# A change to a kernel

A Trainium2 kernel in Tile for eight cores. Each change is traced through the code before it is run; then its result is given, and at the end why.

## The reference

~~~python
import numpy as np
import jax
import jax.numpy as jnp
def _softmax(x, axis=-1):
    return jax.nn.softmax(x, axis=axis)
def _gelu(x):
    return jax.nn.gelu(x, approximate=True)
def _silu(x):
    return jax.nn.silu(x)
def _sigmoid(x):
    return jax.nn.sigmoid(x)
def _layernorm(x, axis=-1, eps=1e-05):
    m = jnp.mean(x, axis=axis, keepdims=True)
    v = jnp.var(x, axis=axis, keepdims=True)
    return (x - m) / jnp.sqrt(v + eps)
def _scatter_add(tgt, idx, src, axis=0):
    return tgt.at[idx].add(src)
def _segment_sum(src, seg, n):
    return jax.ops.segment_sum(src, seg, n)
kernel_name = 'mk_prb_d1_jaxref_r4_eef77a'
def setup_float32(seed: int=0):
    np.random.seed(seed)
    _w = jnp.asarray
    def _L0_attn_setup():
        import jax, jax.numpy as jnp
        import numpy as np
        B, T, D, H = (2, 512, 256, 16)
        DH = D // H
        ROPE_BASE = 10000.0
        def _rope(Xh, cos, sin):
            x0 = Xh[..., 0::2]
            x1 = Xh[..., 1::2]
            r0 = cos * x0 - sin * x1
            r1 = sin * x0 + cos * x1
            return jnp.stack((r0, r1), axis=-1).reshape(Xh.shape)
        key = jax.random.key(0)
        ks = jax.random.split(key, 5)
        s = 1.0 / np.sqrt(D)
        return {'X': jax.random.normal(ks[0], (B, T, D), dtype=jnp.float32), 'W_q': jax.random.normal(ks[1], (D, D), dtype=jnp.float32) * s, 'W_k': jax.random.normal(ks[2], (D, D), dtype=jnp.float32) * s, 'W_v': jax.random.normal(ks[3], (D, D), dtype=jnp.float32) * s, 'W_o': jax.random.normal(ks[4], (D, D), dtype=jnp.float32) * s}
    _L0_attn_in = _L0_attn_setup()
    def _L0_ffn_setup():
        import jax, jax.numpy as jnp
        import numpy as np
        FP8_E4M3_MAX = 448.0
        def fake_quant_fp8(t):
            amax = jnp.max(jnp.abs(t))
            scale = FP8_E4M3_MAX / jnp.maximum(amax, 1e-12)
            q = (t * scale).astype(jnp.float8_e4m3fn).astype(jnp.float32)
            return q / scale
        key = jax.random.key(0)
        k1, k2, k3 = jax.random.split(key, 3)
        d_in, d_out = (256, 256)
        x = jax.random.normal(k1, (4, 2048, d_in), dtype=jnp.float32)
        weight = jax.random.normal(k2, (d_out, d_in), dtype=jnp.float32) * (1.0 / np.sqrt(d_in))
        bias = jax.random.normal(k3, (d_out,), dtype=jnp.float32) * 0.01
        return {'x': x, 'weight': weight, 'bias': bias}
    _L0_ffn_in = _L0_ffn_setup()
    _d = {'L0_attn_X': _L0_attn_in['X'], 'L0_attn_W_q': _L0_attn_in['W_q'], 'L0_attn_W_k': _L0_attn_in['W_k'], 'L0_attn_W_v': _L0_attn_in['W_v'], 'L0_attn_W_o': _L0_attn_in['W_o'], 'L0_ffn_weight': _L0_ffn_in['weight'], 'L0_ffn_bias': _L0_ffn_in['bias']}
    _x0 = _d['L0_attn_X']
    _d['L0_attn_X'] = jax.random.normal(jax.random.fold_in(jax.random.key(0), 1), (8, 512, 256), dtype=_x0.dtype)
    del _x0
    return _d
def reference_float32(L0_attn_X, L0_attn_W_q, L0_attn_W_k, L0_attn_W_v, L0_attn_W_o, L0_ffn_weight, L0_ffn_bias):
    def _L0_attn_ref(X, W_q, W_k, W_v, W_o):
        import jax, jax.numpy as jnp
        import numpy as np
        B, T, D, H = (2, 512, 256, 16)
        DH = D // H
        ROPE_BASE = 10000.0
        def _rope(Xh, cos, sin):
            x0 = Xh[..., 0::2]
            x1 = Xh[..., 1::2]
            r0 = cos * x0 - sin * x1
            r1 = sin * x0 + cos * x1
            return jnp.stack((r0, r1), axis=-1).reshape(Xh.shape)
        b, t, d = X.shape
        Q = X @ W_q.T
        K = X @ W_k.T
        V = X @ W_v.T
        Qh = Q.reshape(b, t, H, DH).transpose(0, 2, 1, 3)
        Kh = K.reshape(b, t, H, DH).transpose(0, 2, 1, 3)
        Vh = V.reshape(b, t, H, DH).transpose(0, 2, 1, 3)
        theta = ROPE_BASE ** (-2.0 * jnp.arange(DH // 2, dtype=jnp.float32) / DH)
        pos = jnp.arange(t, dtype=jnp.float32)
        angles = pos[:, None] * theta[None, :]
        cos = jnp.cos(angles).astype(Qh.dtype)
        sin = jnp.sin(angles).astype(Qh.dtype)
        Qr = _rope(Qh, cos, sin)
        Kr = _rope(Kh, cos, sin)
        scores = jnp.einsum('bhqd,bhkd->bhqk', Qr, Kr) * DH ** (-0.5)
        causal = jnp.triu(jnp.ones((t, t), dtype=bool), 1)
        neg = jnp.finfo(scores.dtype).min
        scores = jnp.where(causal[None, None], neg, scores)
        pattern = jax.nn.softmax(scores, axis=-1)
        heads = jnp.einsum('bhqk,bhkd->bhqd', pattern, Vh)
        out = heads.transpose(0, 2, 1, 3).reshape(b, t, d)
        return out @ W_o.T
    def _L0_ffn_ref(x, weight, bias):
        import jax, jax.numpy as jnp
        import numpy as np
        FP8_E4M3_MAX = 448.0
        def fake_quant_fp8(t):
            amax = jnp.max(jnp.abs(t))
            scale = FP8_E4M3_MAX / jnp.maximum(amax, 1e-12)
            q = (t * scale).astype(jnp.float8_e4m3fn).astype(jnp.float32)
            return q / scale
        xq = fake_quant_fp8(x)
        wq = fake_quant_fp8(weight)
        return jnp.einsum('bsd,od->bso', xq, wq) + bias
    x = L0_attn_X
    xn = _layernorm(x, axis=-1)
    x = x + _L0_attn_ref(xn, L0_attn_W_q, L0_attn_W_k, L0_attn_W_v, L0_attn_W_o) + _L0_ffn_ref(xn, L0_ffn_weight, L0_ffn_bias)
    return x
_drawn_inputs = setup_float32
def setup_float32(seed=0):
    import zlib
    import numpy as np
    out = dict(_drawn_inputs(seed))
    spreads = {}
    factors = {'L0_ffn_bias': 8.0}
    for name, (base, spread) in spreads.items():
        noise = np.random.default_rng([zlib.crc32(name.encode()), seed]).standard_normal(out[name].shape)
        drawn = base * np.exp(spread * noise) if base else spread * noise
        out[name] = jnp.asarray(drawn.astype(out[name].dtype))
    for name, factor in factors.items():
        out[name] = (out[name] * factor).astype(out[name].dtype)
    return out
def setup_inputs():
    return {k: jnp.asarray(v).astype(jnp.bfloat16) for k, v in setup_float32(0).items()}
def reference(**inputs):
    out = reference_float32(**{k: v.astype(jnp.float32) for k, v in inputs.items()})
    return jax.tree.map(lambda v: v.astype(jnp.bfloat16), out)
~~~

## The kernel

This version passes the check below. Parts that the changes do not touch are left out, as marked.

~~~python
import ml_dtypes
import numpy as np
import concourse.bass as bass
from concourse import mybir
from concourse.libnrt import PhysicalAddress, get_dma_mask_from_physical, logical_to_physical_core_id
BF = mybir.dt.bfloat16
F32 = mybir.dt.float32
I32 = mybir.dt.int32
I16 = mybir.dt.int16
ALU = mybir.AluOpType
ACT = mybir.ActivationFunctionType
AX = mybir.AxisListType
ENG = mybir.EngineType
P = 128
# ... lines 15 to 23 stand in the diff
        "L0_attn_X": (chip, None, None),
        "L0_attn_W_v": (chip, None),
        "L0_attn_W_o": (chip, None),
        "L0_ffn_weight": (chip, None),
    }
def _constants():
    ident = np.eye(P, dtype=np.float32)
    spread = np.zeros((P, 256), np.float32)
    for h in range(8):
        for d in range(DH):
            spread[16 * h + d, 32 * h + d] = 1.0
            spread[16 * h + (d ^ 1), 32 * h + 16 + d] = 1.0
    theta = 10000.0 ** (-2.0 * np.arange(DH // 2, dtype=np.float64) / DH)
    ang = np.arange(T, dtype=np.float64)[None, :] * theta[:, None]
    cos, sin = np.cos(ang), np.sin(ang)
    table = np.zeros((P, T), np.float32)
    for h in range(4):
        for d in range(DH):
            table[32 * h + d] = cos[d // 2]
            table[32 * h + 16 + d] = sin[d // 2] * (-1.0 if d % 2 == 0 else 1.0)
    pairsum = np.zeros((P, P), np.float32)
    for r in range(P):
# ... lines 46 to 79 stand in the diff
    x_d, out_d = ins["L0_attn_X"], outs[0]
    consts_d = nc.inline_tensor(_constants(), name="kconsts")
    with (
# ... lines 83 to 86 left out
        tc.psum_pool(name="po", bufs=1) as po,
        tc.manual_schedule(engines={ENG.PE, ENG.Activation, ENG.DVE, ENG.Pool, ENG.SP}),
    ):
# ... lines 90 to 96 stand in the diff
        src = {"q": ins["L0_attn_W_q"], "k": ins["L0_attn_W_k"]}
        def load_w(eng, n):
            eng.dma_start(out=wsb[n][:], in_=src[n].rearrange("(a p) d -> p a d", p=P))
# ... lines 100 to 102 left out
                in_=x_d[0, 256 * h : 256 * h + 256, :].rearrange("(j p) d -> p j d", p=P),
            )
        load_x(0)
# ... lines 106 to 112 stand in the diff
            nc.sync.dma_start(out=wst[32 * i : 32 * i + 32, :], in_=ins[n][:, :])
# ... lines 114 to 120 stand in the diff
        ones2 = sbt([2, P], F32, "ones2")
        epst = sbt([P, 1], F32, "epst")
        st6 = sbt([P, 4, 6], F32, "st6")
# ... lines 124 to 127 left out
        xn = sbt([P, 4, D], BF, "xn")
        xn32 = sbt([P, 4, D], F32, "xn32")
        xnT = sbt([P, 2, T], BF, "xnT")
        wkT, wqT = sbt([P, 2, 512], BF, "wkT"), sbt([P, 2, 512], BF, "wqT")
        vo = sbt([P, 2, 64], BF, "vo")
        vo_all = sbt([P, 8, 2, 64], BF, "vo_all")
        wf = sbt([P, 2, 32], BF, "wf")
        wf_all = sbt([P, 8, 2, 32], BF, "wf_all")
        qk = sbt([P, 4, 2, T], BF, "qk")
        qz = sbt([P, 4, 4, T], BF, "qz")
        kd = sbt([P, 4, T], BF, "kd")
        va = sbt([P, 4, NH, 17], BF, "va")
        pts = {
            (ph, p): sbt([P, 2, 384 if ph == 2 else 512], BF, f"pt{ph}_{p}") for ph in (1, 2, 3) for p in range(8)
        }
        am = sbt([P, 2], F32, "am")
        am1 = sbt([2, 1], F32, "am1")
        amall = sbt([2, 8, 1], F32, "amall")
        amg = sbt([2, 1], F32, "amg")
# ... lines 147 to 159 stand in the diff
        ext = sbt([P, 2, 2], F32, "ext")
        safe = sbt([P, 4], F32, "safe")
        votes = sbt([1, 1], F32, "votes")
        votes_all = sbt([1, 8, 1], F32, "votes_all")
        verdict = sbt([1, 1], I32, "verdict")
        on = sbt([P, 4, NH, DH], BF, "on")
        ot = sbt([P, 4, 2, 128], BF, "ot")
        res = [sbt([P, D], BF, f"res{j}") for j in range(4)]
        gath = [sbt([P, 8, D], BF, f"gath{j}") for j in range(4)]
        gath2 = [sbt([P, 8, D], BF, f"gath2_{j}") for j in range(4)]
        bank_a = po.tile([P, 512], F32, name="bank_a")
        bank_b = po.tile([P, 512], F32, name="bank_b")
        acc = {0: bank_a, 1: bank_b, 2: bank_a, (3, 0): bank_b, (3, 1): bank_a}
        nc.vector.memset(zeros[:], 0.0)
        nc.vector.memset(qz[:, 0:2], 0.0)
# ... lines 175 to 178 left out
        nc.gpsimd.memset(wq8[:], 0.0)
        nc.gpsimd.memset(qz[:, 2:4], 0.0)
        nc.gpsimd.memset(va[:, :, :, 16:17], 1.0)
        nc.gpsimd.tensor_copy(identf[:], ident)
        ops = {}
        ps = {}
        def op(name, *args):
            def add(fn):
                ops[name] = lambda: fn(*args)
                return fn
            return add
# ... lines 190 to 195 stand in the diff
            nc.tensor.matmul(bank_a[:, 272 : 272 + n], lhsT=zeros[:, 0:128], rhs=zeros[:, 0:n], start=True, stop=True)
        def ln_ops(h):
            js = slice(2 * h, 2 * h + 2)
            both = (2 * h, 2 * h + 1)
            @op(f"bn{h}")
            def _():
                for j in both:
                    nc.vector.bn_stats(st6[:, j, :], xs[:, j, :])
                for j in both:
                    nc.vector.bn_aggr(mv[:, j, :], st6[:, j, :])
            @op(f"rs{h}")
            def _():
                nc.scalar.activation(lnv[:, js], mv[:, js, 1], ACT.Ln, bias=epst[:])
                nc.scalar.activation(rstd[:, js], lnv[:, js], ACT.Exp, scale=-0.5)
            @op(f"xa{h}")
            def _():
                for j in both:
                    if ENGINE_OF.get(f"xa{h}") == "A":
                        nc.scalar.activation(
                            xn[:, j, :], xs[:, j, :], ACT.Identity, scale=rstd[:, j : j + 1], bias=nmr[:, j : j + 1]
                        )
                    else:
                        nc.vector.tensor_scalar(
                            xn[:, j, :], xs[:, j, :], mv[:, j, 0:1], rstd[:, j : j + 1], ALU.subtract, ALU.mult
                        )
            @op(f"nm{h}")
            def _():
                nc.vector.scalar_tensor_tensor(nmr[:, js], mv[:, js, 0], -1.0, rstd[:, js], ALU.mult, ALU.mult)
            for j in both:
                @op(f"x32{j}", j)
                def _(j):
                    nc.gpsimd.tensor_scalar(
                        xn32[:, j, :], xs[:, j, :], rstd[:, j : j + 1], nmr[:, j : j + 1], ALU.mult, ALU.add
# ... lines 229 to 244 stand in the diff
                t = ps[f"w{n}"] = pst.tile([P, 2, 512], F32, name="ps", tag="st")
                for dt in range(2):
                    for fo in range(2):
                        nc.tensor.matmul(
                            t[:, dt, fo * 256 : fo * 256 + 256],
                            lhsT=wsb[n][:, fo, dt * 128 : dt * 128 + 128], rhs=spread, start=True, stop=True,
                        )
            for e, cs in ((0, slice(0, 128)), (1, slice(128, 512))):
# ... lines 253 to 269 stand in the diff
            gc = slice(g * 128, g * 128 + 128)
            s = f"{g}{h}"
            def proj(out, wt):
                for dt in range(2):
                    nc.tensor.matmul(out, lhsT=wt[:, dt, gc], rhs=xnT[:, dt, ts], start=dt == 0, stop=dt == 1)
            if (g, h) == (0, 0):
                @op("kp00")
                def _():
                    proj(m_tile("kp00", (P, 2, 256))[:, 1, :], wkT)
                @op("kc00")
                def _():
                    nc.vector.tensor_tensor(qk[:, g, 1, ts], ps["kp00"][:, 1, :], tab, ALU.mult)
                @op("qp00")
                def _():
                    proj(m_tile("qp00", (P, 2, 256))[:, 0, :], wqT)
                @op("qm00")
                def _():
                    nc.vector.tensor_tensor(qk[:, g, 0, ts], ps["qp00"][:, 0, :], tab, ALU.mult)
            else:
                @op(f"kp{s}")
                def _():
                    t = m_tile(f"kp{s}", (P, 2, 256))
                    proj(t[:, 1, :], wkT)
                    proj(t[:, 0, :], wqT)
                @op(f"kc{s}")
                def _():
                    nc.vector.tensor_tensor(
                        qk[:, g, :, ts], ps[f"kp{s}"][:], tab.unsqueeze(1).to_broadcast([P, 2, 256]), ALU.mult
                    )
            @op(f"ks{s}")
            def _():
                nc.tensor.matmul(ps[f"kp{s}"][:, 0, :], lhsT=pairsum, rhs=qk[:, g, 1, ts], start=True, stop=True)
# ... lines 302 to 305 left out
        for e, r0 in (("a", 0), ("b", 2)):
            @op(f"qz00{e}", r0, e)
            def _(r0, e):
                for r in (r0, r0 + 1):
                    spread_q(nc.scalar.copy if ENGINE_OF[f"qz00{e}"] == "A" else nc.vector.tensor_copy, slice(0, 1), 0, r)
        for h, g0, g1 in QZ_BATCHES:
            @op(f"dz{h}{g0}", h, g0, g1)
            def _(h, g0, g1):
                for r in range(4):
                    spread_q(nc.sync.dma_start, slice(g0, g1), h, r)
        def v_ops(h):
            @op(f"v{h}")
            def _():
                t = m_tile(f"v{h}", (P, 2, 256))
                for a in range(2):
                    j = 2 * h + a
                    for dt in range(2):
                        nc.tensor.matmul(
                            t[:, a, :], lhsT=xnT[:, dt, j * 128 : j * 128 + 128], rhs=vo_all[:, :, dt, 0:32],
                            start=dt == 0, stop=dt == 1,
                        )
            ops[f"ve{h}"] = lambda: evacuate(
                f"ve{h}", va[:, 2 * h : 2 * h + 2, :, 0:16], ps[f"v{h}"][:].rearrange("p a (h d) -> p a h d", h=NH)
            )
        def attention_ops(ph, pair):
# ... lines 331 to 339 stand in the diff
                for c0, i, q0, n in blocks:
                    for a, h in enumerate(heads):
                        g = h // 4
                        nc.tensor.matmul(
                            t[:, a, c0 : c0 + n],
# ... lines 345 to 350 stand in the diff
            @op(f"m{ph}{pair}")
            def _():
                if ph == 1:
                    dg = pt[:].rearrange("p a (b c) -> p a b c", b=2)[:, :, :, 0:128]
                    pat = [[0, 2], [0, 2], [1, 128]]
                else:
                    dg = pt[:, :, ph * 128 : ph * 128 + 128]
                    pat = [[0, 2], [1, 128]]
# ... lines 359 to 375 stand in the diff
            nc.vector.tensor_reduce(am[64:96, 1:2], wst[64:96, :], AX.X, ALU.max, apply_absolute_value=True)
        @op("ax")
        def _():
            nc.vector.tensor_reduce(am[:, 0:1], xn32[:], AX.XY, ALU.max, apply_absolute_value=True)
        @op("ap")
        def _():
            t = m_tile("ap")
            nc.tensor.matmul(t[0:2, 0:128], lhsT=am[:], rhs=identf[:], start=True, stop=True)
# ... lines 384 to 390 stand in the diff
            nc.vector.tensor_scalar(amd[:], identf[0:2, 0:2], amg[:], None, ALU.mult)
        @op("sc2")
        def _():
            t = m_tile("sc2")
            nc.tensor.matmul(t[:, 0:2], lhsT=ones2[:], rhs=amd[:], start=True, stop=True)
        @op("sc3")
        def _():
            nc.vector.tensor_scalar(scl[:, 0:2], ps["sc2"][:, 0:2], 1e-12, 1.0 / FP8_MAX, ALU.max, ALU.mult)
            nc.vector.reciprocal(scl[:, 2:4], scl[:, 0:2])
            pair = scl[:, 0:4].rearrange("p (a b) -> p a b", a=2)
            nc.vector.tensor_tensor(scl[:, 4:6], pair[:, :, 0], pair[:, :, 1], ALU.mult)
        xscale, wscale = scl[:, 2:3], scl[:, 3:4]
        step, per_step = scl[:, 4:5], scl[:, 5:6]
        for j in range(4):
            ops[f"xp{j}"] = lambda j=j: nc.gpsimd.tensor_tensor(xpb[:, j, :], xs[:, j, :], biasb[:], ALU.add)
        def magic(e, b):
            nc.vector.tensor_single_scalar(e.bitcast(I16), b.bitcast(I16), 0x7F80, op=ALU.bitwise_and)
            nc.vector.tensor_scalar(e, e, MIN_NORMAL, ROUND_MAGIC, ALU.max, ALU.mult)
# ... lines 409 to 423 stand in the diff
            for dt in range(2):
                nc.tensor.matmul(
                    t[:, dt * 32 : dt * 32 + 32], lhsT=wq8[:, dt * 128 : dt * 128 + 128], rhs=ident[:, 64:96],
# ... lines 427 to 433 stand in the diff
            def _():
                nc.gpsimd.tensor_scalar(xb[:, js], xn32[:, js], xscale, 1.0, ALU.mult, ALU.mult)
            @op(f"qx{i}1")
            def _():
                magic(xe[:, js], xb[:, js])
            @op(f"qx{i}2")
            def _():
                nc.vector.scalar_tensor_tensor(xu[:, js], xn32[:, js], xscale, xe[:, js], ALU.mult, ALU.add)
            @op(f"qx{i}3")
            def _():
                eng = nc.gpsimd if ENGINE_OF[f"qx{i}3"] == "G" else nc.vector
# ... lines 445 to 458 stand in the diff
            nc.vector.reciprocal(rs[:, j, hs], o[:, :, 16])
            nc.vector.scalar_tensor_tensor(
                on[:, j, hs, :], o[:, :, 0:16], per_step, rs[:, j, hs].unsqueeze(2).to_broadcast([P, n, DH]),
# ... lines 462 to 470 stand in the diff
                    out, lhsT=xqT[:, dt, j * 128 : j * 128 + 128], rhs=wf_all[:, :, dt, :], start=dt == 0, stop=False
                )
        def wo(j, f, out):
            nc.tensor.matmul(out, lhsT=ot[:, j, f, :], rhs=vo_all[:, :, f, 32:64], start=False, stop=f == 1)
        def out_ops(j):
            @op(f"n{j}")
            def _():
# ... lines 478 to 488 stand in the diff
                out = ps[f"t{j}"][:, 0, :]
                ffn(j, out)
                for f in range(2):
                    wo(j, f, out)
            @op(f"r{j}")
            def _():
                nc.vector.scalar_tensor_tensor(res[j][:], ps[f"t{j}"][:, 0, :], step, xpb[:, j, :], ALU.mult, ALU.add)
        for j in range(3):
            out_ops(j)
        @op("n3a")
        def _():
# ... lines 500 to 510 stand in the diff
            ffn(3, out)
# ... lines 512 to 519 stand in the diff
        @op("r3")
        def _():
            nc.vector.scalar_tensor_tensor(res[3][:], ps["f3"][:, 0, :], step, xpb[:, 3, :], ALU.mult, ALU.add)
        @op("flA")
        def _():
            first = rs[:].rearrange("p j h -> p (j h)")[:, 0:56]
            nc.vector.tensor_reduce(ext[:, 0, 0:1], first, AX.X, ALU.min)
            nc.vector.tensor_reduce(ext[:, 1, 0:1], first, AX.X, ALU.max)
        @op("flB")
        def _():
            last = rs[:, 3, 8:16]
            nc.vector.tensor_reduce(ext[:, 0, 1:2], last, AX.X, ALU.min)
            nc.vector.tensor_reduce(ext[:, 1, 1:2], last, AX.X, ALU.max)
            nc.vector.tensor_single_scalar(safe[:, 0:2], ext[:, 0, :], SUM_LO, op=ALU.is_ge)
            nc.vector.tensor_single_scalar(safe[:, 2:4], ext[:, 1, :], SUM_HI, op=ALU.is_le)
        @op("flP")
        def _():
# ... lines 537 to 543 stand in the diff
                nc.vector.tensor_reduce(verdict[:], votes_all[:], AX.XY, ALU.add)
        def attend_with_max(h, j, on2):
            w = 128 * (j + 1)
            q = qz[:].rearrange("p g r t -> p (g r) t")[:, bass.ds(h, 1), j * 128 : j * 128 + 128].squeeze(1)
            k = kd[:, bass.ds(h // 4, 1), 0:w].squeeze(1)
            sp = pst.tile([P, 2, 512], F32, name="ps", tag="st")
# ... lines 550 to 556 left out
            nc.vector.tensor_single_scalar(mx[:], mx[:], -0.25, op=ALU.mult)
            pb = wk.tile([P, 512], BF, name="pb")
            nc.scalar.activation(pb[:, 0:w], sc[:, 0:w], ACT.Exp, scale=0.25, bias=mx[:])
            sm = wk.tile([P, 1], F32, name="sm")
            nc.vector.tensor_reduce(sm[:], pb[:, 0:w], AX.X, ALU.add)
            nc.vector.reciprocal(sm[:], sm[:])
            tp = pm.tile([P, 512], F32, name="ps", tag="m")
            for i in range(j + 1):
                nc.tensor.matmul(
                    tp[:, i * 128 : i * 128 + 128], lhsT=pb[:, i * 128 : i * 128 + 128], rhs=ident, start=True, stop=True
                )
            pt = wk.tile([P, 512], BF, name="ptf")
            nc.vector.tensor_copy(pt[:, 0:w], tp[:, 0:w])
            o = pm.tile([P, 512], F32, name="ps", tag="m")
            for i in range(j + 1):
                v = va[:, i, bass.ds(h, 1), 0:16].squeeze(1)
                nc.tensor.matmul(o[:, 0:16], lhsT=pt[:, i * 128 : i * 128 + 128], rhs=v, start=i == 0, stop=i == j)
            nc.vector.tensor_scalar(on2[:, j, bass.ds(h, 1), :].squeeze(1), o[:, 0:16], sm[:], per_step, ALU.mult, ALU.mult)
        def redo():
            on2 = sbt([P, 4, NH, DH], BF, "on2")
# ... lines 577 to 579 left out
            for j in range(4):
                tp = pm.tile([P, 512], F32, name="ps", tag="m")
                for f in range(2):
                    nc.tensor.matmul(
                        tp[:, f * 128 : f * 128 + 128],
                        lhsT=on2[:, j, 8 * f : 8 * f + 8, :].rearrange("p h e -> p (h e)"), rhs=ident, start=True, stop=True,
                    )
                ot2 = wk.tile([P, 2, 128], BF, name="ot2")
                nc.vector.tensor_copy(ot2[:], tp[:, 0:256].rearrange("p (f q) -> p f q", f=2))
                out = pm.tile([P, 512], F32, name="ps", tag="m")
                ffn(j, out[:, 0:256])
                for f in range(2):
                    nc.tensor.matmul(
                        out[:, 0:256], lhsT=ot2[:, f, :], rhs=vo_all[:, :, f, 32:64], start=False, stop=f == 1
# ... lines 594 to 625 stand in the diff
            x_round_ops(h)
            for g in range(4):
                qk_ops(g, h)
        spread_ops("k", wkT)
        spread_ops("q", wqT)
        for ph in (1, 2, 3):
# ... lines 632 to 638 stand in the diff
                    spin(int(name[1:]))
                else:
                    ops[name]()
# ... lines 642 to 644 left out
~~~

## The check

Each version is built for the chip and then run in the instruction-level simulator with its race detector on. The run must end, and the outputs must be finite and agree with the reference within bounds. A version can fail by a data race, a semaphore race, a deadlock, NaN or inf, wrong values, a read of memory that it has not written, or a refusal by the build. The simulator fills memory that was never written with NaN and refuses most reads of bytes that still belong to an earlier tile. Tile gives a tile its slot at its first write; tiles of one tag take their slots in the order in which the code first writes them, while other ready work may be reordered; a deadlock over slots is found when the kernel is built.

## Change 1, to the kernel above

~~~diff
--- before.py
+++ after.py
@@ -15,9 +15,10 @@
 NH, DH, T, D = 16, 16, 512, 256
 LN_EPS = 1e-5
 FP8_MAX = 448.0
-ROUND_MAGIC = 1.5 * 2.0**20
+ROUND_MAGIC = 1.5 * 2.0**4
 MIN_NORMAL = 2.0**-6
 SUM_LO, SUM_HI = 1e-20, 1e20
+MASKED = -1e30
 def input_shard_spec():
     chip = ("core_a", "core_b", "hbm")
     return {
@@ -46,34 +47,36 @@
         for c in range(P):
             if r // 32 == c // 32 and r % 16 == c % 16:
                 pairsum[r, c] = 1.0
-    return np.concatenate([ident, spread, pairsum, table], axis=1).astype(ml_dtypes.bfloat16)
+    key, query = np.arange(P)[:, None], np.arange(P)[None, :]
+    mask = np.where(key > query, MASKED, 0.0)
+    return np.concatenate([ident, spread, pairsum, table, mask], axis=1).astype(ml_dtypes.bfloat16)
 def _route_to_rank0(arm):
     rank = arm.logical % 8
     p0 = logical_to_physical_core_id(arm.logical - rank, arm.node_id_4, trn_type="TRN2")
     pa = PhysicalAddress.from_phys(p0, node_id=arm.node_id_4)
     return rank, pa, get_dma_mask_from_physical(arm.pa.phys, p0)
-def _arrivals_at_rank0(arm):
+def _arrivals_at_rank0(arm, r0, r1):
     n = 0
-    for r in range(1, 8):
+    for r in range(r0, r1):
         pr = logical_to_physical_core_id(arm.logical + r, arm.node_id_4, trn_type="TRN2")
         n += bin(get_dma_mask_from_physical(pr, arm.pa.phys)).count("1")
     return n
 QZ_BATCHES = ((0, 1, 2), (0, 2, 4), (1, 0, 2), (1, 2, 4))
 ORDER = """
 *240 *240 *240 *240 *240 *240 *240 *240 *240 *240 *240 *240 *240 *240 bn0 wk rs0 nm0 wq xa0 x320 wke0 bn1 wke1
-x321 ft0 vo aw xt0 voe xp3 wqe0 rs1 kp00 qp00 wqe1 xp2 kc00 qm00 ks00 vb nm1 kd00 qz00a xp0 kp20 xa1 qz00b
-kp30 x322 kc20 s11 x323 s10 kc30 e11 ks20 xp1 ax ks30 dz02 kd20 m11 kd30 ft1 e10 kp10 xt1 m10 kc10 ap ar ks10
-dz01 kp01 bc kd10 kp11 kc01 s16 kc11 s17 e16 ks01 ks11 dz10 kd01 e17 s14 kd11 m16 v1 e14 m17 sc1 s12 ve1 sc2
-s13 m14 e12 sc3 kp21 e13 gw s15 kc21 kp31 e15 m12 qw1 s23 kc31 ks21 gx0 s33 e23 kd21 qw2 ks31 dz12 e33 qx01
-s31 kd31 v0 qx02 e31 m33 s20 ve0 gx1 fw e20 s22 qx03 m15 w10 fwe w11 e22 s21 qx11 fb m13 w12 fx0 e21 qx12 s25
-m22 w13 m20 w14 fxe0 e25 s26 m21 w15 qx13 m31 w16 e26 w17 s27 m25 n0 m23 fx1 e27 s35 m26 fxe1 t0 w20 e35 m27
-s24 te0 n1 w21 f0 e24 m35 s32 r0 t1 m24 s36 e32 te1 snd0 w22 f1 e36 m32 s30 r1 w23 w24 e30 w25 m36 w26 w27 s34
-n2 st0 snd1 s37 m30 e34 t2 w30 te2 w31 w32 e37 w33 m34 f2 n3a w34 st1 r2 w35 m37 t3a w36 flA w37 snd2 te3a n3b
-f3a flB t3b te3b f3b flP r3 flE st2 snd3 st3 flG flV
+x321 ft0 vo wqe0 xt0 wqe1 voe xp2 aw kp00 qp00 kc00 rs1 xp0 qm00 ks00 nm1 xp3 kd00 kp30 qz00a qz00b kp20 x323
+kc30 xa1 s10 x322 s11 kc20 e10 ks30 xp1 ax ks20 dz02 kd30 m10 kd20 ft1 e11 kp10 vb xt1 ap m11 kc10 ar ks10
+dz01 kp11 bc kd10 kp01 kc11 s16 kc01 s17 e16 ks11 ks01 dz10 kd11 e17 s15 kd01 m16 v1 e15 m17 sc1 s12 ve1 sc2
+s13 m15 e12 sc3 kp31 e13 gw m12 s14 v0 kc31 e14 gx0 s23 qw m13 ve0 ks31 s30 qx01 e23 gx1 fw w10 w11 kd31 w12
+e30 w13 m14 fwe s32 qx02 fb kp21 m23 e32 qx11 s20 m30 kc21 qx03 w14 w15 e20 w16 qx12 w17 dz12 ks21 s22 kd21 n1
+s33 m32 e22 m20 fx0 qx13 w30 e33 fxe0 s31 m22 n0 t1 fx1 e31 s21 m33 te1 fxe1 f1 e21 m31 t0 s25 r1 w20 te0 s24
+m21 e25 f0 e24 m25 s26 r0 w21 w22 e26 m24 s27 snd0 w23 w24 e27 w25 m26 s35 w26 m27 s34 e35 w27 w31 n2 w32 e34
+w33 m35 st0 s36 snd1 n3a t2 s37 e36 m34 te2 flA f2 e370 m36 w34 r2 w35 e371 w36 w370 st1 t3a snd2 n3b te3a
+*240 w371 f3a n3c flB t3b te3b f3b flP r3 flE st2 snd3 st3 flG flV
 """.split()
 ENGINE_OF = dict(item.split(":") for item in """
-xt0:A xa1:A xt1:V wke0:A wke1:A wqe0:V wqe1:A voe:V kd00:A kd01:V kd10:A kd11:V kd20:A kd21:V kd30:A kd31:V
-qz00a:V qz00b:V ve0:V ve1:V te0:V te1:V te2:V te3a:V te3b:A qx03:V qx13:V fwe:A fxe0:V fxe1:V
+xt0:V xa1:A xt1:V wke0:A wke1:A wqe0:A wqe1:A voe:V kd00:V kd01:V kd10:A kd11:V kd20:A kd21:A kd30:A kd31:V
+qz00a:A qz00b:V ve0:A ve1:V te0:V te1:V te2:V te3a:A te3b:A qx03:G qx13:V fwe:V fxe0:V fxe1:V
 """.split())
 def kernel(tc, ins, outs):
     nc = tc.nc
@@ -90,7 +93,7 @@
         def sbt(shape, dtype, name):
             return sb.tile(shape, dtype, name=name)
         xs = sbt([P, 4, D], BF, "xs")
-        cst = sbt([P, 1024], BF, "cst")
+        cst = sbt([P, 1152], BF, "cst")
         wsb = {n: sbt([P, 2, D], BF, f"w_{n}") for n in ("q", "k")}
         wst = sbt([P, D], BF, "wst")
         biasb = sbt([P, D], BF, "biasb")
@@ -106,7 +109,7 @@
         nc.scalar.dma_start(out=cst[:, 0:384], in_=consts_d[:, 0:384])
         load_w(nc.sync, "k")
         load_w(nc.scalar, "q")
-        nc.sync.dma_start(out=cst[:, 384:1024], in_=consts_d[:, 384:1024])
+        nc.sync.dma_start(out=cst[:, 384:1152], in_=consts_d[:, 384:1152])
         load_x(1)
         nc.gpsimd.memset(wst[96:128, :], 0.0)
         for i, n in enumerate(("L0_attn_W_v", "L0_attn_W_o", "L0_ffn_weight")):
@@ -114,7 +117,7 @@
         nc.sync.dma_start(out=biasb[:], in_=ins["L0_ffn_bias"][:].unsqueeze(0).to_broadcast([P, D]))
         nc.scalar.preload_act_table_set("natural_log_exp_and_others")
         ident, spread = cst[:, 0:128], cst[:, 128:384]
-        pairsum, table = cst[:, 384:512], cst[:, 512:1024]
+        pairsum, table, mask = cst[:, 384:512], cst[:, 512:1024], cst[:, 1024:1152]
         zeros = sbt([P, 240], BF, "zeros")
         ones = sbt([P, 1], F32, "ones")
         identf = sbt([P, P], F32, "identf")
@@ -147,13 +150,13 @@
         amd = sbt([2, 2], F32, "amd")
         scl = sbt([P, 6], F32, "scl")
         xpb = sbt([P, 4, D], F32, "xpb")
-        w32 = sbt([P, D], F32, "w32")
+        wu = sbt([P, D], BF, "wu")
         wb = sbt([P, D], BF, "wb")
         we = sbt([P, D], BF, "we")
         wq8 = sbt([P, D], BF, "wq8")
         xb = sbt([P, 4, D], BF, "xb")
         xe = sbt([P, 4, D], BF, "xe")
-        xu = sbt([P, 4, D], F32, "xu")
+        xu = sbt([P, 4, D], BF, "xu")
         xq8 = sbt([P, 4, D], BF, "xq8")
         xqT = sbt([P, 2, T], BF, "xqT")
         rs = sbt([P, 4, NH], F32, "rs")
@@ -190,6 +193,8 @@
         def m_tile(name, shape=(P, 512)):
             ps[name] = pm.tile(list(shape), F32, name="ps", tag="m")
             return ps[name]
+        def flat_bf(name):
+            return ps[name][:].bitcast(BF).rearrange("p a b -> p (a b)")
         def evacuate(name, out, in_):
             (nc.scalar.copy if ENGINE_OF[name] == "A" else nc.vector.tensor_copy)(out, in_)
         def spin(n):
@@ -229,16 +234,19 @@
                     )
             @op(f"ft{h}")
             def _():
-                t = m_tile(f"ft{h}", (P, 2, 256))
+                m_tile(f"ft{h}", (P, 2, 256))
                 for a in range(2):
                     for dt in range(2):
-                        nc.tensor.matmul(
-                            t[:, dt, a * 128 : a * 128 + 128],
-                            lhsT=xn[:, 2 * h + a, dt * 128 : dt * 128 + 128], rhs=ident, start=True, stop=True,
+                        c0 = dt * 256 + a * 128
+                        nc.tensor.transpose(
+                            flat_bf(f"ft{h}")[:, c0 : c0 + 128], xn[:, 2 * h + a, dt * 128 : dt * 128 + 128], ident
                         )
             @op(f"xt{h}")
             def _():
-                evacuate(f"xt{h}", xnT[:, :, 256 * h : 256 * h + 256], ps[f"ft{h}"][:])
+                evacuate(
+                    f"xt{h}", xnT[:, :, 256 * h : 256 * h + 256],
+                    flat_bf(f"ft{h}")[:, 0:512].rearrange("p (a b) -> p a b", a=2),
+                )
         def spread_ops(n, wt):
             @op(f"w{n}")
             def _():
@@ -253,17 +261,16 @@
                 ops[f"w{n}e{e}"] = lambda e=e, cs=cs: evacuate(f"w{n}e{e}", wt[:, :, cs], ps[f"w{n}"][:, :, cs])
         @op("vo")
         def _():
-            t = m_tile("vo")
+            m_tile("vo", (P, 2, 256))
             for dt in range(2):
-                nc.tensor.matmul(
-                    t[:, dt * 64 : dt * 64 + 64], lhsT=wst[:, dt * 128 : dt * 128 + 128], rhs=ident[:, 0:64],
-                    start=True, stop=True,
+                nc.tensor.transpose(
+                    flat_bf("vo")[:, dt * 64 : dt * 64 + 64], wst[:, dt * 128 : dt * 128 + 128], ident[:, 0:64]
                 )
-        ops["voe"] = lambda: evacuate("voe", vo[:], ps["vo"][:, 0:128].rearrange("p (a b) -> p a b", a=2))
+        ops["voe"] = lambda: evacuate("voe", vo[:], flat_bf("vo")[:, 0:128].rearrange("p (a b) -> p a b", a=2))
         def gather(sem, every, mine, pattern):
             inc = cc.remote_dma_broadcast_einops(every, mine, remote_sem=cc.sems[sem], repeat=pattern)
             cc.wait_inc(cc.sems[sem], inc, acquire=[every])
-        ops["vb"] = lambda: gather(5, vo_all[:], vo[:], "R p a f -> S p R a f")
+        ops["vb"] = lambda: gather(6, vo_all[:], vo[:], "R p a f -> S p R a f")
         def qk_ops(g, h):
             ts = slice(256 * h, 256 * h + 256)
             tab = table[:, ts]
@@ -331,9 +338,20 @@
             w = 512 if ph == 3 else 384
             pt = pts[ph, pair]
             heads = (2 * pair, 2 * pair + 1)
+            last = (ph, pair) == (3, 7)
             @op(f"s{ph}{pair}")
             def _():
                 t = ps[ph, pair] = pst.tile([P, 2, 512], F32, name="ps", tag="st")
+                if last:
+                    for a, h in enumerate(heads):
+                        for i in range(4):
+                            out = t[:, a, i * 128 : i * 128 + 128]
+                            nc.tensor.matmul(
+                                out, lhsT=kd[:, 3, i * 128 : i * 128 + 128], rhs=qz[:, 3, h % 4, 384:512],
+                                start=True, stop=i < 3,
+                            )
+                        nc.tensor.matmul(out, lhsT=ident, rhs=mask, start=False, stop=True)
+                    return
                 blocks = ((0, 0, 0, 256), (256, 1, 128, 128)) if ph == 1 else tuple(
                     (i * 128, i, ph * 128, 128) for i in range(ph + 1)
                 )
@@ -345,6 +363,25 @@
                             lhsT=kd[:, g, i * 128 : i * 128 + 128], rhs=qz[:, g, h % 4, q0 : q0 + n],
                             start=True, stop=True,
                         )
+            def weigh(a):
+                h = heads[a]
+                if ph == 1:
+                    todo = ((0, 0, 0), (1, 128, 0), (1, 256, 1))
+                else:
+                    todo = tuple((ph, i * 128, i) for i in range(ph + 1))
+                for j, c0, i in todo:
+                    out = acc[3, 0 if last else pair // 4] if j == 3 else acc[j]
+                    nc.tensor.matmul(
+                        out[:, h * 17 : h * 17 + 17], lhsT=pt[:, a, c0 : c0 + 128], rhs=va[:, i, h, :],
+                        start=i == 0, stop=i == j,
+                    )
+            if last:
+                for a in range(2):
+                    @op(f"e{ph}{pair}{a}", a)
+                    def _(a):
+                        nc.scalar.activation(pt[:, a, :], ps[ph, pair][:, a, :], ACT.Exp, scale=0.25)
+                    ops[f"w{ph}{pair}{a}"] = lambda a=a: weigh(a)
+                return
             @op(f"e{ph}{pair}")
             def _():
                 nc.scalar.activation(pt[:, :, 0:w], ps[ph, pair][:, :, 0:w], ACT.Exp, scale=0.25)
@@ -359,17 +396,8 @@
                 nc.gpsimd.affine_select(dg, dg, pat, ALU.is_ge, 0.0, base=0, channel_multiplier=-1)
             @op(f"w{ph}{pair}")
             def _():
-                for a, h in enumerate(heads):
-                    if ph == 1:
-                        todo = ((0, 0, 0), (1, 128, 0), (1, 256, 1))
-                    else:
-                        todo = tuple((ph, i * 128, i) for i in range(ph + 1))
-                    for j, c0, i in todo:
-                        out = acc[3, pair // 4] if j == 3 else acc[j]
-                        nc.tensor.matmul(
-                            out[:, h * 17 : h * 17 + 17], lhsT=pt[:, a, c0 : c0 + 128], rhs=va[:, i, h, :],
-                            start=i == 0, stop=i == j,
-                        )
+                for a in range(2):
+                    weigh(a)
         cstate = {}
         @op("aw")
         def _():
@@ -384,7 +412,7 @@
         @op("ar")
         def _():
             nc.vector.tensor_reduce(am1[:], ps["ap"][0:2, 0:128], AX.X, ALU.max)
-        ops["bc"] = lambda: gather(4, amall[:], am1[:], "R p f -> S p R f")
+        ops["bc"] = lambda: gather(5, amall[:], am1[:], "R p f -> S p R f")
         @op("sc1")
         def _():
             nc.vector.tensor_reduce(amg[:], amall[:], AX.XY, ALU.max)
@@ -409,15 +437,12 @@
         fr = slice(64, 96)
         @op("gw")
         def _():
-            nc.gpsimd.tensor_scalar(wb[fr], wst[fr], scl[fr, 3:4], 1.0, ALU.mult, ALU.mult)
-            nc.gpsimd.tensor_scalar(w32[fr], wst[fr], scl[fr, 3:4], 1.0, ALU.mult, ALU.mult)
-        @op("qw1")
-        def _():
+            nc.vector.tensor_scalar(wb[fr], wst[fr], scl[fr, 3:4], None, ALU.mult)
             magic(we[fr], wb[fr])
-        @op("qw2")
-        def _():
-            nc.gpsimd.tensor_tensor(w32[fr], w32[fr], we[fr], ALU.add)
-            nc.gpsimd.tensor_tensor(wq8[fr], w32[fr], we[fr], ALU.subtract)
+        @op("qw")
+        def _():
+            nc.vector.scalar_tensor_tensor(wu[fr], wst[fr], scl[fr, 3:4], we[fr], ALU.mult, ALU.add)
+            nc.vector.tensor_tensor(wq8[fr], wu[fr], we[fr], ALU.subtract)
         @op("fw")
         def _():
             t = m_tile("fw")
@@ -427,7 +452,7 @@
                     start=True, stop=True,
                 )
         ops["fwe"] = lambda: evacuate("fwe", wf[:], ps["fw"][:, 0:64].rearrange("p (a b) -> p a b", a=2))
-        ops["fb"] = lambda: gather(6, wf_all[:], wf[:], "R p a f -> S p R a f")
+        ops["fb"] = lambda: gather(7, wf_all[:], wf[:], "R p a f -> S p R a f")
         def x_round_ops(i):
             js = slice(2 * i, 2 * i + 2)
             @op(f"gx{i}")
@@ -445,14 +470,17 @@
                 eng.tensor_tensor(xq8[:, js], xu[:, js], xe[:, js], ALU.subtract)
             @op(f"fx{i}")
             def _():
-                t = m_tile(f"fx{i}", (P, 2, 256))
+                m_tile(f"fx{i}", (P, 2, 256))
                 for dt in range(2):
                     for a in range(2):
-                        nc.tensor.matmul(
-                            t[:, dt, a * 128 : a * 128 + 128],
-                            lhsT=xq8[:, 2 * i + a, dt * 128 : dt * 128 + 128], rhs=ident, start=True, stop=True,
-                        )
-            ops[f"fxe{i}"] = lambda: evacuate(f"fxe{i}", xqT[:, :, 256 * i : 256 * i + 256], ps[f"fx{i}"][:])
+                        c0 = dt * 256 + a * 128
+                        nc.tensor.transpose(
+                            flat_bf(f"fx{i}")[:, c0 : c0 + 128], xq8[:, 2 * i + a, dt * 128 : dt * 128 + 128], ident
+                        )
+            ops[f"fxe{i}"] = lambda: evacuate(
+                f"fxe{i}", xqT[:, :, 256 * i : 256 * i + 256],
+                flat_bf(f"fx{i}")[:, 0:512].rearrange("p (a b) -> p a b", a=2),
+            )
         def normalise(j, hs, a):
             n = hs.stop - hs.start
             o = a[:, hs.start * 17 : hs.stop * 17].rearrange("p (h e) -> p h e", e=17)
@@ -462,9 +490,7 @@
                 ALU.mult, ALU.mult,
             )
         def flip_o(j, f, out):
-            nc.tensor.matmul(
-                out, lhsT=on[:, j, 8 * f : 8 * f + 8, :].rearrange("p h e -> p (h e)"), rhs=ident, start=True, stop=True
-            )
+            nc.tensor.transpose(out, on[:, j, 8 * f : 8 * f + 8, :].rearrange("p h e -> p (h e)"), ident)
         def ffn(j, out):
             for dt in range(2):
                 nc.tensor.matmul(
@@ -478,11 +504,11 @@
                 normalise(j, slice(0, 16), acc[j])
             @op(f"t{j}")
             def _():
-                t = m_tile(f"t{j}", (P, 2, 256))
+                m_tile(f"t{j}", (P, 2, 256))
                 for f in range(2):
-                    flip_o(j, f, t[:, 1, f * 128 : f * 128 + 128])
+                    flip_o(j, f, flat_bf(f"t{j}")[:, 512 + f * 128 : 512 + f * 128 + 128])
             ops[f"te{j}"] = lambda: evacuate(
-                f"te{j}", ot[:, j], ps[f"t{j}"][:, 1, :].rearrange("p (f q) -> p f q", f=2)
+                f"te{j}", ot[:, j], flat_bf(f"t{j}")[:, 512:768].rearrange("p (f q) -> p f q", f=2)
             )
             @op(f"f{j}")
             def _():
@@ -500,11 +526,15 @@
             normalise(3, slice(0, 8), acc[3, 0])
         @op("n3b")
         def _():
-            normalise(3, slice(8, 16), acc[3, 1])
+            normalise(3, slice(8, 14), acc[3, 1])
+        @op("n3c")
+        def _():
+            normalise(3, slice(14, 16), acc[3, 0])
         @op("t3a")
         def _():
-            flip_o(3, 0, m_tile("t3a")[:, 0:128])
-        ops["te3a"] = lambda: evacuate("te3a", ot[:, 3, 0], ps["t3a"][:, 0:128])
+            m_tile("t3a", (P, 2, 256))
+            flip_o(3, 0, flat_bf("t3a")[:, 0:128])
+        ops["te3a"] = lambda: evacuate("te3a", ot[:, 3, 0], flat_bf("t3a")[:, 0:128])
         @op("f3a")
         def _():
             out = m_tile("f3", (P, 2, 256))[:, 0, :]
@@ -512,8 +542,9 @@
             wo(3, 0, out)
         @op("t3b")
         def _():
-            flip_o(3, 1, m_tile("t3b")[:, 0:128])
-        ops["te3b"] = lambda: evacuate("te3b", ot[:, 3, 1], ps["t3b"][:, 0:128])
+            m_tile("t3b", (P, 2, 256))
+            flip_o(3, 1, flat_bf("t3b")[:, 0:128])
+        ops["te3b"] = lambda: evacuate("te3b", ot[:, 3, 1], flat_bf("t3b")[:, 0:128])
         @op("f3b")
         def _():
             wo(3, 1, ps["f3"][:, 0, :])
@@ -537,7 +568,7 @@
             t = m_tile("flP")
             nc.tensor.matmul(t[0:1, 0:4], lhsT=ones[:], rhs=safe[:], start=True, stop=True)
         ops["flE"] = lambda: nc.vector.tensor_reduce(votes[:], ps["flP"][0:1, 0:4], AX.X, ALU.add)
-        ops["flG"] = lambda: gather(7, votes_all[:], votes[:], "R p f -> S p R f")
+        ops["flG"] = lambda: gather(8, votes_all[:], votes[:], "R p f -> S p R f")
         @op("flV")
         def _():
             with nc.allow_low_precision(reason="a count of at most 4096"):
@@ -594,32 +625,36 @@
                     )
                 res[j] = sbt([P, D], BF, f"res2_{j}")
                 nc.vector.scalar_tensor_tensor(res[j][:], out[:, 0:256], step, xpb[:, j, :], ALU.mult, ALU.add)
-            for j in range(4):
-                send(j, gath2, 8)
-            for j in range(4):
-                collect(j, gath2, 8, nc.gpsimd)
-        def send(j, gath, sem0):
+            send(range(4), gath2, lambda r: 9)
+            collect(range(4), gath2, lambda r: 9, ((1, 8),), nc.gpsimd)
+        def send(js, gath, sem):
             for arm in tc.SwitchCoreId([ENG.Pool], n=256):
                 rank, pa, mask = _route_to_rank0(arm)
                 if rank != 0:
-                    cc.remote_dma(
-                        gath[j][:, rank, :], res[j][:], remote_sem=cc.sems[sem0 + j],
-                        pid=pa.pnc, routing_id=pa.rid, dma_engine_mask=mask,
-                    )
-        def collect(j, gath, sem0, eng):
+                    for j in js:
+                        cc.remote_dma(
+                            gath[j][:, rank, :], res[j][:], remote_sem=cc.sems[sem(rank)],
+                            pid=pa.pnc, routing_id=pa.rid, dma_engine_mask=mask,
+                        )
+        def collect(js, gath, sem, groups, eng):
             for arm in tc.SwitchCoreId(list({ENG.Pool, eng.engine}), n=256):
-                rank, pa, mask = _route_to_rank0(arm)
-                if rank == 0:
-                    eng.dma_start(out=out_d[0, 128 * j : 128 * j + 128, :], in_=res[j][:])
-                    cc.wait_entry_barrier(synchronizes=[gath[j][:]])
-                    cc.wait_inc(cc.sems[sem0 + j], _arrivals_at_rank0(arm), acquire=[gath[j][:]])
-                    eng.dma_start(
-                        out=out_d[1:8, 128 * j : 128 * j + 128, :].rearrange("b p d -> p b d"),
-                        in_=gath[j][:, 1:8, :],
-                    )
-        for j in range(4):
-            ops[f"snd{j}"] = lambda j=j: send(j, gath, 0)
-            ops[f"st{j}"] = lambda j=j: collect(j, gath, 0, nc.sync)
+                if arm.logical % 8 == 0:
+                    for j in js:
+                        eng.dma_start(out=out_d[0, 128 * j : 128 * j + 128, :], in_=res[j][:])
+                    for r0, r1 in groups:
+                        got = [gath[j][:, r0:r1, :] for j in js]
+                        cc.wait_entry_barrier(synchronizes=got)
+                        cc.wait_inc(cc.sems[sem(r0)], len(js) * _arrivals_at_rank0(arm, r0, r1), acquire=got)
+                        for j in js:
+                            eng.dma_start(
+                                out=out_d[r0:r1, 128 * j : 128 * j + 128, :].rearrange("b p d -> p b d"),
+                                in_=gath[j][:, r0:r1, :],
+                            )
+        for j in range(3):
+            ops[f"snd{j}"] = lambda j=j: send((j,), gath, lambda r: j)
+            ops[f"st{j}"] = lambda j=j: collect((j,), gath, lambda r: j, ((1, 8),), nc.sync)
+        ops["snd3"] = lambda: send((3,), gath, lambda r: 3 + r // 4)
+        ops["st3"] = lambda: collect((3,), gath, lambda r: 3 + r // 4, ((1, 4), (4, 8)), nc.sync)
         for h in range(2):
             ln_ops(h)
             v_ops(h)
@@ -632,7 +667,7 @@
             for pair in range(8):
                 attention_ops(ph, pair)
         with tc.collective(
-            replica_groups=[list(range(8))], shared_outs=[t[:] for t in (amall, vo_all, wf_all, votes_all, *gath, *gath2)], sems=12
+            replica_groups=[list(range(8))], shared_outs=[t[:] for t in (amall, vo_all, wf_all, votes_all, *gath, *gath2)], sems=10
         ) as cc:
             for name in ORDER:
                 if name[0] == "*":
~~~

### Trace

**Step 1. The hunks.**
- Constants: `ROUND_MAGIC` 1.5·2^20 → 1.5·2^4; new `MASKED`; `_constants` gains `mask`.
- `_arrivals_at_rank0` takes a rank range.
- `ORDER` and `ENGINE_OF` are rewritten; a late `*240`; `qw`, `e370`, `e371`, `w370`, `w371`, `n3c` are new.
- `cst` 1024 → 1152 columns; `w32` becomes `wu` in BF; `xu` becomes BF.
- `flat_bf`; `ft`, `vo`, `fx`, `t`, `t3a`, `t3b` become `nc.tensor.transpose` into BF views of tag "m".
- Gather semaphores move to 5, 6, 7, 8; redo uses 9; `sems=10`.
- `attention_ops` special-cases (3,7): mask by matmul, split exp, accumulation in `bank_b`.
- `gw`/`qw` move to the Vector engine.
- `send`/`collect` take lists, a semaphore function and rank groups.

**Step 2. Constant widths.** 128+256+128+512+128 = 1152, matching `cst` and both DMAs (0:384, 384:1152). `mask` is columns 1024:1152, written before any use. SBUF shrinks: +256 B for `cst`, −512 for `wu`, −2048 for `xu`.

**Step 3. Does rounding through BF still give e4m3?** For |b| in [2^k, 2^(k+1)), `e` = 24·2^k, exact in BF. `xu` lies in [22, 26]·2^k, inside one binade starting at 16·2^k. BF has 7 fraction bits, so its spacing is 2^(k+4−7) = 2^(k−3), the e4m3 spacing. The old form gave 2^(k+20−23), the same value. At the floor, 2^−6 gives 2^−9, the subnormal step. `xu − xe` is a small multiple of that step and exact in BF. If `b` rounds up to the next binade, the value sits next to 2^(k+1), which both grids hold. The Vector engine computes in fp32 and converts once on output, so only near-ties can move. Values hold.

**Step 4. `gw` and `qw`.** All operands use `fr` = 64:96, one start quadrant, so the quadrant hazard of two SBUF inputs does not arise. `scl` has 128 rows from `sc3`; the order has sc3 before gw, gw before qw, qw before fw. `wq8` outside those rows was memset. The tile `w32` appears nowhere in the printed after-code.

**Step 5. Transposes.** `[P,2,256]` F32 viewed as BF and flattened has 1024 columns, one 2 KiB bank. `ft`: c0 = dt·256 + a·128 gives 0, 128, 256, 384; the read of 0:512 split in two gives [P,2,256] in the same order. `t{j}`: BF 512:768 is bytes 1024–1536; `f{j}` writes F32 `[:,0,:]`, bytes 0–1024. Disjoint. The Trainium skill's PSUM page says a 2-byte transpose writes pairs as aligned words, overwrites and clears the bank's bits; every run here has unit step, even length and an even start, and no group is open in those banks. Input and output share one dtype, BF, as a transpose's must on trn2. Reading BF from PSUM is legal.
`vo` passes `ident[:, 0:64]`: in.T [128,128] times [128,64] gives [128,64], which matches the output slice, and the read of 0:128 covers dt 0 and 1. Whether the builder insists on a square identity is not printed; this stays as residual risk.

**Step 6. The mask matmul.** After the i loop, `out` is columns 384:512 of half `a`. Group i=3 opens with start=True, stop=False; the mask matmul follows at once with start=False, stop=True. The i=3 start clears the bank's bits and sets its own columns, so the mask adds. lhsT=`ident` gives mask[key, query]; score rows are keys, columns queries, and key > query gets −1e30. 0·(−1e30) is 0, so no NaN. exp(−2.5e29) is 0. Blocks 0–2 hold only earlier keys and need no mask. The next `a` uses the other bank.

**Step 7. Bank reuse by pair (3,7).** Heads 14 and 15 use `bank_b` columns 238:272. Writers of `bank_b`: w10..w17, then w30..w33, then w370, w371. n1 precedes w30; n3a follows w33 and precedes w370. n3c follows w371 and reads `acc[3, 0]` 14·17:16·17 = 238:272. n3b reads `bank_a` 136:238 after w34, w35, w36. n0 precedes w20; n2 follows w27 and precedes w34. `start` clears bits only between closed groups. flA needs rows 0–2 plus heads 0:8 of row 3, all earlier; flB and t3b follow n3c.

**Step 8. Can the late `*240` collide with n3b?** It writes `bank_a` 272:512 on TensorE while n3b may read the same bank. Both accesses are to one tile, `bank_a`, and Tile orders same-bank pairs of two engines within a tensor. No group is open there after w36. Ordered, not a race.

**Step 9. Order of producers and readers.**
- First: qz00a/b and kd00 come before s10.
- Half 0: kc30, kc20 precede dz02, before s16, s15; kc10 precedes dz01, then kd10 before s12.
- Half 1: kc11, kc01 precede dz10, with kd11 before s23; kc31, kc21 precede dz12, with kd21 before s25.
- ve1 and ve0 precede w10. Every m precedes its w, e.g. m24 before w24, m36 before w36; e371 precedes w371.
- x320–x323 precede ax; qx03 before fx0, qx13 before fx1; fb before f1.
Every evacuated name has an engine entry, te3b included.

**Step 10. Slots.** The pool sizes stand in lines left out. At most two "m" tiles are live: ft0/vo; kp00/qp00; kp30/kp20; ft1/kp10; kp10/ap; kp10/kp11; kp11/kp01; kp31/v0; kp31/fw; t1/fx1; t1/t0; f3/t3b; f3/flP. Each third tile waits for a reader earlier in the order: ap for xt1, kp11 for ar, kp01 for kd10, t0 for fxe1. "st" holds at most two: s10/s11, s12/s13, s23/s30, s32/s20, s36/s37. With two slots each, no cycle arises.

**Step 11. Semaphores.** snd0–2: 0, 1, 2. snd3: 3+r//4, ranks 1–3 on 3, ranks 4–7 on 4. collect: `sem(1)` = 3 counted over 1..3, `sem(4)` = 4 over 4..7. Gathers use 5–8, redo 9; ten in all. The closure `lambda r: j` binds the outer default argument, so j is not late. Redo sums four sends from each of seven ranks on one semaphore and waits for `4 * arrivals`, the full total, so no early fill can pass it. `got` slices equal the slices read by the output DMA. Could rank 0 block in st1 while the others need it? Their snd1 depends only on gathers vb, bc, fb, which every core issues earlier. No cycle. The entry barrier is called twice in st3's arm; its internals are not printed, yet separate earlier calls already repeat it.

**Step 12. Weighing.** No printed line leads to a fault. The riskiest new access is (3,7) accumulating into `bank_b`, closed by n1 standing before w370 and n3c after w371. Residual risks are the non-square identity in `vo` and builder checks on the second barrier. The forecast is a pass.

Verdict before the run: it passes the check (chance of passing: 80 in 100).

### Result

The version passed the check.

## Why change 1 passed

A near version gave wrong values:

~~~text
AssertionError: relative error 3.672814e-02 > 2e-2
assert 0.03672813539436382 < 0.02
~~~

From that version to this one (the hunks that bear on the fault; 2 others are left out):

~~~diff
--- before.py
+++ after.py
@@ -65,17 +65,17 @@
 ORDER = """
 *240 *240 *240 *240 *240 *240 *240 *240 *240 *240 *240 *240 *240 *240 bn0 wk rs0 nm0 wq xa0 x320 wke0 bn1 wke1
-x321 ft0 vo wqe0 xt0 rs1 voe xp3 aw kp00 wqe1 qp00 kc00 xp0 qm00 ks00 xp2 kd00 kp20 qz00b nm1 kp30 x323 kc20
-qz00a s11 x322 kc30 xa1 ks20 s10 xp1 ax kd20 ks30 dz02 vb kd30 ft1 e10 kp10 xt1 e11 m10 kc10 ap ar m11 ks10
-dz01 kp01 kd10 bc kp11 kc01 s16 kc11 s17 e16 ks01 ks11 dz10 kd01 e17 s14 kd11 m16 v0 e14 m17 s12 sc1 kp21 ve0
-m14 e12 s13 kc21 sc2 w10 m12 s15 e13 sc3 ks21 w11 e15 w12 kd21 s32 gx0 gw kp31 m13 e32 qw s21 m15 w13 kc31 w14
-e21 fw s31 gx1 qx01 dz12 ks31 fwe s23 e31 m21 kd31 v1 fb qx02 m32 w15 e23 s20 m31 ve1 w16 w17 e20 qx03 s22 m23
-n1 fx0 e22 s30 m20 fxe0 w20 n0 w21 e30 m22 s24 w22 qx11 t1 t0 e24 w23 s27 m30 te0 qx12 f0 e27 m24 s26 r0 te1
-w24 m27 s25 qx13 e26 snd0 f1 e25 s36 m26 r1 fx1 m25 e36 s33 fxe1 w25 w26 w27 e33 s34 m36 st0 n2 snd1 w30 w31
-e34 s35 m33 t2 w32 e35 te2 w33 m34 s37 n3a f2 m35 st1 flA e370 w34 r2 w35 e371 w36 w370 t3a snd2 n3b *240 w371
-te3a f3a n3c flB t3b te3b f3b flP r3 st2 flE snd3 st3 flG flV
+x321 ft0 vo wqe0 xt0 wqe1 voe xp2 aw kp00 qp00 kc00 rs1 xp0 qm00 ks00 nm1 xp3 kd00 kp30 qz00a qz00b kp20 x323
+kc30 xa1 s10 x322 s11 kc20 e10 ks30 xp1 ax ks20 dz02 kd30 m10 kd20 ft1 e11 kp10 vb xt1 ap m11 kc10 ar ks10
+dz01 kp11 bc kd10 kp01 kc11 s16 kc01 s17 e16 ks11 ks01 dz10 kd11 e17 s15 kd01 m16 v1 e15 m17 sc1 s12 ve1 sc2
+s13 m15 e12 sc3 kp31 e13 gw m12 s14 v0 kc31 e14 gx0 s23 qw m13 ve0 ks31 s30 qx01 e23 gx1 fw w10 w11 kd31 w12
+e30 w13 m14 fwe s32 qx02 fb kp21 m23 e32 qx11 s20 m30 kc21 qx03 w14 w15 e20 w16 qx12 w17 dz12 ks21 s22 kd21 n1
+s33 m32 e22 m20 fx0 qx13 w30 e33 fxe0 s31 m22 n0 t1 fx1 e31 s21 m33 te1 fxe1 f1 e21 m31 t0 s25 r1 w20 te0 s24
+m21 e25 f0 e24 m25 s26 r0 w21 w22 e26 m24 s27 snd0 w23 w24 e27 w25 m26 s35 w26 m27 s34 e35 w27 w31 n2 w32 e34
+w33 m35 st0 s36 snd1 n3a t2 s37 e36 m34 te2 flA f2 e370 m36 w34 r2 w35 e371 w36 w370 st1 t3a snd2 n3b te3a
+*240 w371 f3a n3c flB t3b te3b f3b flP r3 flE st2 snd3 st3 flG flV
 """.split()
 ENGINE_OF = dict(item.split(":") for item in """
-xt0:V xa1:A xt1:V wke0:A wke1:A wqe0:A wqe1:A voe:V kd00:V kd01:V kd10:A kd11:V kd20:A kd21:V kd30:A kd31:V
-qz00a:A qz00b:A ve0:V ve1:V te0:V te1:A te2:V te3a:A te3b:A qx03:V qx13:V fwe:A fxe0:V fxe1:V
+xt0:V xa1:A xt1:V wke0:A wke1:A wqe0:A wqe1:A voe:V kd00:V kd01:V kd10:A kd11:V kd20:A kd21:A kd30:A kd31:V
+qz00a:A qz00b:V ve0:A ve1:V te0:V te1:V te2:V te3a:A te3b:A qx03:G qx13:V fwe:V fxe0:V fxe1:V
 """.split())
 def kernel(tc, ins, outs):
~~~

The change could most easily break in `ORDER`, where one PSUM tile serves several row blocks. `acc = {0: bank_a, 1: bank_b, 2: bank_a, ...}` puts row blocks 0 and 2 in the same columns of `bank_a`. `w20` writes heads 0 and 1 there, columns 0:34, with `start=i == 0`, so it replaces what stands in them. `n0` must therefore be issued first.

In the passing version `n0` stands before `t1`, well ahead of `w20`. The kernel before the change also had `n0` ahead of `w20`.

The near version lists `w20 n0 w21`. Tile tracks dependencies in the order in which the code issues instructions, so `n0` waits for `w20` and reads the new contents. Row block 0 then takes heads 0 and 1 from queries 256 to 383, with their own sums as divisors. The values are finite, correctly ordered and wrong, which fits `relative error 3.672814e-02 > 2e-2` and no race report.

The message names no place, so this pair is read from the code. The rule, also from the code: a reused accumulator must be read before its next writer is issued.

The other lines shown to differ move operations and engines without putting another reader after the next writer of its accumulator: `n1` precedes `w30`, `n2` precedes `w34` and `n3a` precedes `w370` in both versions. Two hunks are not printed, and a version that differs only in the places of `n0` and `w20` is not shown.

On a chip. No chip run of this version is shown, and a pass in the simulator leaves that open.

The trace in hindsight. The forecast was right. Step 7 decided it: it lists the users of the shared banks and states "n0 precedes w20", the very order that the near version breaks. No step's conclusion is found false. In step 10 the pair s32/s20 does not overlap in the listed order, since `e32` stands before `s20`; the bound of two still holds. Recounted against the code: 1152 constant columns, the spacing 2^(k−3), columns 238:272 for heads 14 and 15, 136:238 for `n3b`, and ten semaphores.

Step 12 named pair (3,7) in `bank_b` as the riskiest access; the near run points to `w20` and `n0` instead.

Step 5's square-identity doubt rested on unseen builder checks, step 10 assumed two slots per tag without the left-out pool lines, and step 11 left the second barrier open. The pass shows that none of the three breaks the build or the simulator run; it does not show the number of slots.

To carry over. When an issue list is reordered and one PSUM tile serves several row blocks in turn, check for each block that its reader is listed before the first writer of the next block. Between such a reader and writer Tile makes the listed order safe from races, not right.
